# A change to a kernel

A Trainium2 kernel in raw Bass. Each change is traced through the code before it is run; then its result is given, and at the end why.

## The inputs

From the reference program:

~~~python
kernel_name = 'mk_macaron_d1_jaxref_r4_fe6fb5'
~~~

The reference program's inputs, by name, type and shape:

~~~text
L0_attn_u: float32 [2, 1024, 512]
L0_attn_W_in: float32 [2320, 512]
L0_attn_conv_w: float32 [1280, 1, 4]
L0_attn_conv_b: float32 [1280]
L0_attn_dt_bias: float32 [16]
L0_attn_A_log: float32 [16]
L0_attn_D: float32 [16]
L0_attn_norm_w: float32 [1024]
L0_attn_W_out: float32 [512, 1024]
L0_ffn_W_router: float32 [512, 8]
L0_ffn_We_gate: float32 [8, 512, 352]
L0_ffn_We_up: float32 [8, 512, 352]
L0_ffn_We_down: float32 [8, 352, 512]
L0_ffn_Ws_gate: float32 [512, 704]
L0_ffn_Ws_up: float32 [512, 704]
L0_ffn_Ws_down: float32 [704, 512]
~~~

## The kernel

This version passes the check below. Parts that the changes do not touch are left out, as marked.

~~~python
import concourse.bass as bass
from concourse import mybir
P = 128
D = 512
KD = D // P
TOK = 2048
NT = TOK // P
NB = 4
TB = NT // NB
BATCH = 2
BPB = NB // BATCH
TPB = NT // BATCH
NE = 8
FE = 352
NS = 2
NX = NE + NS
TOPK = 2
TS = 2 * P
NTL = (TOPK * TOK + NE * (TS - 1)) // TS
SJ = NS * NB // 2
JOBS = SJ + NTL + SJ
SETS = NS + NTL + NS
FCH = [(0, 128), (128, 128), (256, 96)]
NF = len(FCH)
HEADS = 16
HD = 64
DI = HEADS * HD
KI = DI // P
NCH = 10
TAPS = 4
WU = 256
NWU = 9
HG = 4
GH = HEADS // HG
EPS = 1e-5
ROUTE = 0.5
DECAY_FLOOR = -120.0
MASKED = -30000.0
HALVES = [(0, 0), (0, 1), (1, 0)]
LOG1P = [1.0 / (2 * k + 1) for k in range(1, 9)]
PLAN = ("ffn", "mixer", "ffn")
class Chain:
    def __init__(self, eng, sem):
        self.eng, self.sem, self.count, self.turn = eng, sem, 0, 0
    def mark(self, ins):
        ins.then_inc(self.sem, 1)
        self.count += 1
    def join(self):
        self.eng.wait_ge(self.sem, self.turn + self.count)
    def step(self, ins):
        self.mark(ins)
        self.join()
    def enter(self, i, per_turn):
        self.turn, self.start, self.per_turn = i * per_turn, self.count, per_turn
    def leave(self, turns):
        assert self.count - self.start == self.per_turn, self.count - self.start
        self.count += (turns - 1) * self.per_turn
        self.turn = 0
def program(nc, x, w_router, w_gate, w_up, w_down, w_in, w_dt, conv, heads, norm_w, w_out, out):
    routed_x = nc.dram_tensor("routed_x", (NTL * TS, D), mybir.dt.float32, kind="Internal").ap()
    routed_y = nc.dram_tensor("routed_y", (NTL * TS, D), mybir.dt.float32, kind="Internal").ap()
    F, R, B16, U32 = mybir.dt.float32, mybir.dt.float32r, mybir.dt.bfloat16, mybir.dt.uint32
    ACT, ALU, AX = mybir.ActivationFunctionType, mybir.AluOpType, mybir.AxisListType
    def sb(name, shape, dt=F):
        return nc.alloc_sbuf_tensor(name, shape, dt)
    def sem(name):
        return nc.alloc_semaphore(name)
    def each(ap, n):
        return ap.rearrange("p (a o) -> p a o", o=1).broadcast_to([P, ap.shape[1], n])
    def some(ap, n):
        return ap.rearrange("p (o a) -> p o a", o=1).broadcast_to([P, n, ap.shape[1]])
    X = sb("X", [P, NT, D])
# ... lines 73 to 80 left out
    zero = sb("zero", [P, 1])
# ... lines 82 to 113 left out
    def placer():
        at = [(arena + 63) // 64 * 64]
        def place(name, shape, dt=F):
            size = {F: 4, R: 4, U32: 4, B16: 2}[dt]
            for n in shape[1:]:
                size *= n
            t = nc.alloc_sbuf_tensor_at(name, shape, dt, offset=at[0])
            at[0] += (size + 63) // 64 * 64
            return t
        return place
# ... lines 124 to 134 left out
    XS = 2 * KD * D * 4
# ... lines 136 to 138 left out
    xn_at, xs0_at, xs1_at = (t[:].tensor.manual_sbuf_range[0] for t in (xn, xs0, xs1))
    zero_row = ff("zero_row", [P, D])
    xg = nc.alloc_sbuf_tensor_at("xg", [P, 2, 2, D], F, offset=xn_at)
    yg = nc.alloc_sbuf_tensor_at("yg", [P, 2, TOPK, D], F, offset=xn_at + 8 * D * 2)
    ys = nc.alloc_sbuf_tensor_at("ys", [P, 2, 2, D], F, offset=xs0_at)
    xgT = nc.alloc_sbuf_tensor_at("xgT", [P, 2, 2, KD, TS], R, offset=xs1_at)
    mx = placer()
    xb = mx("xb", [P, 2, KD, D], R)
    w_raw = mx("w_raw", [P, 2, KD, WU])
    w_hl = mx("w_hl", [P, 2, 2, KD, WU], R)
    wdt = mx("wdt", [P, KD, HEADS])
    wo = mx("wo", [P, 2, KI, D], R)
    xn_m = mx("xn_m", [P, 2, D])
    pre = mx("pre", [P, 2, TAPS - 1 + D])
    halo = mx("halo", [P, NCH, TAPS - 1])
    acc = mx("acc", [P, 2, D])
    xc = mx("xc", [P, NCH, D])
    zs = mx("zs", [P, TB, DI])
    S = mx("S", [P, DI])
    L = mx("L", [P, HEADS, P])
    xdt = mx("xdt", [P, DI])
    xw = mx("xw", [P, DI])
    xD = mx("xD", [P, DI])
    GB = mx("GB", [P, 2 * P])
    Bt = GB[:, P:2 * P]
    y = mx("y", [P, 2, DI])
    ysq = mx("ysq", [P, DI], B16)
    yT = mx("yT", [P, 2, KI, P], R)
    ssq = mx("ssq", [P, 2])
    rs = mx("rs", [P, 2])
    NQ = TB * HEADS
    d_x = mx("d_x", [P, NQ])
    d_e = mx("d_e", [P, NQ])
    d_z = mx("d_z", [P, NQ])
    d_q = mx("d_q", [P, NQ])
    d_p = mx("d_p", [P, NQ])
# ... lines 175 to 178 left out
    ecs = mx("ecs", [P, NQ])
    dec = mx("dec", [P, NQ])
    wd = mx("wd", [P, NQ])
    bank = [nc.alloc_psum_tensor(f"bank{i}", [P, 512], F) for i in range(8)]
# ... lines 183 to 188 left out
    READY = 6
# ... lines 190 to 249 left out
    m_dx = sem("m_dx")
    m_de = sem("m_de")
# ... lines 252 to 254 left out
    m_dec = sem("m_dec")
# ... lines 256 to 265 left out
    m_C = sem("m_C")
# ... lines 267 to 269 left out
    m_D = sem("m_D")
    m_Sd = sem("m_Sd")
    m_S = sem("m_S")
    m_E = sem("m_E")
    m_yi = sem("m_yi")
    m_yg = sem("m_yg")
# ... lines 276 to 282 left out
    m_zero = sem("m_zero")
    H0, LO0, DN0, Y0, ST0 = 2, 2, 2, 2, 1
    EVEN, ODD = (NTL + 1) // 2, NTL // 2
    def phase_counts(k):
        return PLAN[:k].count("ffn"), PLAN[:k].count("mixer")
    def wait_residual(eng, k):
        nf, nm = phase_counts(k)
        if k and PLAN[k - 1] == "ffn":
            eng.wait_ge(f_acc, nf * 2 * SJ * TB)
            eng.wait_ge(g_add, nf * TOPK * NT)
        elif k:
            eng.wait_ge(m_res, nm * NT)
    def loop_waits(eng, i):
        def after(s, n, each_turn, unit=1):
            if isinstance(n, int) and n <= 0:
                return
            eng.wait_ge(s, (i * each_turn + n) * unit)
        def settle(*sems):
            for s, each_turn in sems:
                eng.wait_ge(s, i * each_turn + each_turn)
        return after, settle
    block = nc.Block()
    with block:
# ... lines 306 to 332 left out
                def rows(j, q):
                    sp.dma_start(xg[:, q], routed_x[bass.ds(j * TS, TS), :].rearrange("(a p) n -> p a n", p=P))\
                        .then_inc(t_xg[q], 16)
# ... lines 336 to 383 left out
        def _(pool):
# ... lines 385 to 409 left out
            def rsqrt_ln(tiles, signal):
                n = tiles.stop - tiles.start
                own.step(pool.tensor_tensor(rstd[:, tiles], rstd[:, tiles], eps[:].broadcast_to([P, n]), ALU.add))
                pool.tensor_tensor(rstd[:, tiles], rstd[:, tiles], mhalf[:, 0:n], ALU.pow).then_inc(signal, 1)
# ... lines 414 to 416 left out
                def weights(piece, g, parity):
                    raw, hl = ((g_raw, g_hl), (u_raw, u_hl), (d_raw, d_hl))[piece]
                    pool.wait_ge(f_whi, g * 3 + (piece + 1))
                    if piece < 2:
                        pool.tensor_tensor(hl[:, parity, 1], raw[:], hl[:, parity, 0].bitcast(F), ALU.subtract)\
                            .then_inc(f_wlo, 1)
                    else:
                        fw = FE - 2 * P
                        pool.tensor_tensor(hl[:, parity, 1, 0:2], raw[:, 0:2], hl[:, parity, 0, 0:2].bitcast(F),
                                           ALU.subtract)
                        pool.tensor_tensor(hl[0:fw, parity, 1, 2], raw[0:fw, 2], hl[0:fw, parity, 0, 2].bitcast(F),
                                           ALU.subtract).then_inc(f_wlo, 1)
# ... lines 429 to 461 left out
                            weights(piece, g0 + NS + NTL + 1, 0)
                    if t >= 2:
                        pool.wait_ge(g_add, (nf * NT + t - 1) * TOPK)
                    for slot in range(TOPK):
                        pool.indirect_dma_start(yg[:, t % 2, slot], None, routed_y, slot_rows(slot * NT + t))\
                            .then_inc(g_y[t % 2], 16)
            def mixer(k):
                _, nm = phase_counts(k)
                wait_residual(pool, k)
                zeros3 = zero[:].broadcast_to([P, TAPS - 1])
                def turn(i):
                    after, settle = loop_waits(pool, i)
                    pool.tensor_tensor(S[:], zero[:].broadcast_to([P, DI]), zero[:].broadcast_to([P, DI]), ALU.add)\
                        .then_inc(m_zero, 1)
                    def unit_lo(w):
                        after(m_whi, w + 1, BPB * NWU)
                        pool.tensor_tensor(w_hl[:, w % 2, 1], w_raw[:, w % 2], w_hl[:, w % 2, 0].bitcast(F),
                                           ALU.subtract).then_inc(m_wlo, 1)
                    def halos(n, c):
                        after(m_conv, n - 1, BPB * NCH)
                        head = pre[:, c % 2, 0:TAPS - 1]
                        if j == 0:
                            pool.tensor_tensor(head, zeros3, zeros3, ALU.add).then_inc(m_hin, 1)
                        else:
                            after(m_hout, c + 1, NCH * (BPB - 1))
                            pool.tensor_tensor(head, halo[:, c], zeros3, ALU.add).then_inc(m_hin, 1)
                        if j < BPB - 1:
                            after(m_pre, n + 1, BPB * NCH)
                            pool.tensor_tensor(halo[:, c], pre[:, c % 2, D:D + TAPS - 1], zeros3, ALU.add)\
                                .then_inc(m_hout, 1)
                    def rms(n):
                        after(m_sq, n + 1, TPB)
                        it = slice(n % 2, n % 2 + 1)
                        own.step(pool.tensor_tensor(rs[:, it], ssq[:, it], by_di[:], ALU.mult))
                        own.step(pool.tensor_tensor(rs[:, it], rs[:, it], eps[:], ALU.add))
                        pool.tensor_tensor(rs[:, it], rs[:, it], mhalf[:, 0:1], ALU.pow).then_inc(m_rs, 1)
                    unit_lo(0)
                    for j in range(BPB):
                        for u in range(NWU):
                            w = j * NWU + u
                            if w + 1 < BPB * NWU:
                                unit_lo(w + 1)
                            if u < 5:
                                halos(j * NCH + 2 * u, 2 * u)
                                halos(j * NCH + 2 * u + 1, 2 * u + 1)
                            if u == 0 and j:
                                rms(j * TB - 1)
                        for q in range(TB):
                            n = j * TB + q
                            hq = slice(q * HEADS, (q + 1) * HEADS)
                            pool.wait_ge(l_var, i * TPB + (n + TB + 1))
                            rsqrt_ln(slice(q, q + 1), l_rstd)
                            after(m_xdt, n + 1, TPB)
                            after(m_dec, j + 1, BPB)
                            after(m_D, n, TPB)
                            pool.tensor_tensor(xw[:].rearrange("p (h d) -> p h d", d=HD),
                                               xdt[:].rearrange("p (h d) -> p h d", d=HD),
                                               each(wd[:, hq], HD), ALU.mult).then_inc(m_xw, 1)
                            if q >= 1:
                                rms(n - 1)
                            after(m_C, n + 1, TPB)
                            after(m_S, n, TPB)
                            pool.wait_ge(m_zero, i + 1)
                            pool.tensor_tensor(S[:].rearrange("p (h d) -> p h d", d=HD),
                                               S[:].rearrange("p (h d) -> p h d", d=HD),
                                               each(dec[:, hq], HD), ALU.mult).then_inc(m_Sd, 1)
                            after(m_yc, n + 1, TPB)
                            after(m_xD, n + 1, TPB)
                            pool.tensor_tensor(y[:, n % 2], y[:, n % 2], xD[:], ALU.add).then_inc(m_yd, 1)
                            after(m_yi, n + 1, TPB)
                            after(m_z, 8 * (j + 1), 8 * BPB)
                            pool.tensor_tensor(y[:, n % 2], y[:, n % 2], zs[:, q], ALU.mult).then_inc(m_yg, 1)
                    rms(TPB - 1)
                    settle((m_C, TPB), (m_S, TPB), (m_conv, BPB * NCH), (m_D, TPB))
                for q in range(TB):
                    pool.wait_ge(l_var, q + 1)
                    rsqrt_ln(slice(q, q + 1), l_rstd)
                with pool.Fori(0, BATCH) as i:
# ... lines 540 to 545 left out
        def _(act):
            act.wait_ge(s_const, 4 * 16)
            own = Chain(act, c_act)
            own.step(act.activation(negA[:], hp[:, HEADS:2 * HEADS], ACT.Exp))
            def split_hi(dst, src, signal):
                act.activation(dst, src, ACT.Copy).then_inc(signal, 1)
            def ffn(k):
# ... lines 553 to 555 left out
                def weights(piece, g, parity):
                    raw, hl, arrived, n = ((g_raw, g_hl, f_graw, 16), (u_raw, u_hl, f_uraw, 16),
                                           (d_raw, d_hl, f_draw, 32))[piece]
                    act.wait_ge(arrived, (g + 1) * n)
                    if piece < 2:
                        split_hi(hl[:, parity, 0], raw[:], f_whi)
                    else:
                        act.activation(hl[:, parity, 0, 0:2], raw[:, 0:2], ACT.Copy)
                        split_hi(hl[0:FE - 2 * P, parity, 0, 2], raw[0:FE - 2 * P, 2], f_whi)
# ... lines 565 to 576 left out
                act.wait_ge(n_sh, nf + 1)
                act.activation(r_b[:], r_a[:], ACT.Exp).then_inc(n_ex, 1)
                def chunk(job, c, par, width, before):
                    fw = FCH[c][1]
                    v = job * NF + c
                    act.wait_ge(f_gu, v + 1)
                    act.wait_ge(f_hlo, v - 1 + LO0)
                    act.activation(gate[0:fw, par, 0:width], bank[par][0:fw, 0:width], ACT.Silu).then_inc(f_silu, 1)
                    act.wait_ge(f_h, v + 1 + H0)
                    if c == 0 and before:
                        act.wait_ge(*before)
                    split_hi(hT[0:fw, 0, c, 0:width], gate[0:fw, par, 0:width], f_hhi)
                def x_hi(t, bk):
                    act.wait_ge(b_tp, nf * 2 * TB + t - 2 * TB + 1)
                    split_hi(xs[(t // TB + 1) % 2][:, 0, :, t % TB * P:(t % TB + 1) * P],
                             bank[bk][:].rearrange("p (c t) -> p c t", c=KD), b_hi)
                def rows_hi(j, q, banks):
                    for a in range(2):
                        act.wait_ge(t_tp, (j + nf * NTL) * 2 + (a + 1))
                        split_hi(xgT[:, q, 0, :, a * P:(a + 1) * P],
                                 bank[banks[a]][:].rearrange("p (c t) -> p c t", c=KD), t_hi)
                def results(j, q, before):
                    for a in range(2):
                        act.wait_ge(t_dn, (j + nf * NTL) * 2 + (a + 1 + DN0))
                        if a == 0:
                            act.wait_ge(t_st[q], before * 16 + ST0)
                        act.activation(ys[:, q, a], bank[4 + a][:], ACT.Copy).then_inc(t_y, 1)
                    act.wait_ge(t_y, (j + nf * NTL + 1) * 2 + Y0)
                    act.dma_start(routed_y[bass.ds(j * TS, TS), :].rearrange("(a p) n -> p a n", p=P), ys[:, q])\
                        .then_inc(t_st[q], 16)
# ... lines 607 to 648 left out
            def mixer(k):
# ... lines 650 to 655 left out
                def turn(i):
                    after, settle = loop_waits(act, i)
                    def unit_hi(w):
                        after(m_raw[w % 2], w // 2 + 1, BPB * NWU // 2, unit=16)
                        if w >= 2:
                            jj, u = divmod(w - 2, NWU)
                            if u < 5:
                                after(m_cp, jj * NCH + 2 * u + 2, BPB * NCH)
                            else:
                                after(m_zp, jj * 8 + (u - 5) * 2 + 2, 8 * BPB)
                        split_hi(w_hl[:, w % 2, 0], w_raw[:, w % 2], m_whi)
                    def conv_in(n, c):
                        b = bank[c % 2]
                        after(m_cp, n + 1, BPB * NCH)
                        after(m_conv, n - 1, BPB * NCH)
                        after(m_hout, min(n - 1, NCH), NCH * (BPB - 1))
                        act.activation(pre[:, c % 2, TAPS - 1:], b[:], ACT.Copy).then_inc(m_pre, 1)
                        after(m_xc, n - 1, BPB * NCH)
                        act.activation(acc[:, c % 2], b[:], ACT.Identity, bias=cw[:, c, TAPS:TAPS + 1],
                                       scale=cw[:, c, TAPS - 1:TAPS]).then_inc(m_pre2, 1)
                    def conv_out(n, c):
                        after(m_conv, n + 1, BPB * NCH)
                        act.activation(xc[:, c], acc[:, c % 2], ACT.Silu).then_inc(m_xc, 1)
                    def y_hi(n):
                        for half in range(2):
                            after(m_F, 2 * n + half + 1, 2 * TPB)
                            after(m_out, n, TPB)
                            split_hi(yT[:, 0, 4 * half:4 * half + 4],
                                     bank[6 + half][:].rearrange("p (c t) -> p c t", c=4), m_yhi)
                    def squares(n):
                        after(m_yg, n + 1, TPB)
                        after(m_rs, n - 1, TPB)
                        after(m_sq, n, TPB)
                        act.activation(ysq[:], y[:, n % 2], ACT.Square, accum_out=ssq[:, n % 2:n % 2 + 1]).then_inc(m_sq, 1)
                    unit_hi(0)
                    for j in range(BPB):
                        if j:
                            after(m_yg, j * TB, TPB)
                            after(m_D, j * TB, TPB)
                        for u in range(NWU):
                            w = j * NWU + u
                            if w + 1 < BPB * NWU:
                                unit_hi(w + 1)
                            if u < 5:
                                for c in (2 * u, 2 * u + 1):
                                    n = j * NCH + c
                                    conv_in(n, c)
                                    if c >= 1:
                                        conv_out(n - 1, c - 1)
                                if u == 0 and j:
                                    y_hi(j * TB - 1)
                                    squares(j * TB - 1)
                                if u == 3:
                                    after(m_dx, j + 1, BPB)
                                    act.activation(d_e[:], d_z[:], ACT.Exp).then_inc(m_de, 1)
                            else:
                                if u == 5:
                                    conv_out(j * NCH + NCH - 1, NCH - 1)
                                for half in range(2):
                                    n = j * 8 + (u - 5) * 2 + half
                                    after(m_zp, n + 1, 8 * BPB)
                                    act.activation(zs[:, 2 * half:2 * half + 2, (u - 5) * WU:(u - 4) * WU],
                                                   bank[6 + half][:].rearrange("p (q n) -> p q n", q=2),
                                                   ACT.Silu).then_inc(m_z, 1)
                        after(m_cs, j + 1, BPB)
                        after(m_ncs, j + 1, BPB)
                        cs, tot = bank[2][:, NQ:2 * NQ], bank[2][:, 2 * NQ:3 * NQ]
                        act.activation(ecs[:], cs, ACT.Exp)
                        act.activation(dec[:], tot, ACT.Exp)
                        act.activation(wd[:], d_p[:], ACT.Exp).then_inc(m_dec, 1)
                        for q in range(TB):
                            n = j * TB + q
                            for g in range(HG):
                                after(m_B, HG * n + g + 1, HG * TPB)
                                after(m_E, n, TPB)
                                for h in range(g * GH, (g + 1) * GH):
                                    ins = act.activation(L[:, h], bank[g % 2][:, (h % GH) * P:(h % GH + 1) * P], ACT.Exp,
                                                         bias=ncs[:, q * HEADS + h:q * HEADS + h + 1])
                                ins.then_inc(m_L, 1)
                                if g == 0:
                                    after(m_G, n + 1, TPB)
                                    after(m_D, n, TPB)
                                    after(m_M, HG * n, HG * TPB)
                                    act.activation(GB[:], bank[3][:, 0:2 * P], ACT.Copy).then_inc(m_Bt, 1)
# ... lines 740 to 758 left out
        def _(dve):
            own = Chain(dve, c_dve)
            def ln_stats(tiles, places, signal):
                for xt, s in zip(tiles, places):
                    own.mark(dve.bn_stats(stats[:, s, :], xt))
                own.join()
                dve.tensor_copy(spare[:], mhalf[:, 0:1])
                for s in places:
                    own.mark(dve.bn_aggr(mv[:, s, :], stats[:, s, :]))
                own.join()
                dve.tensor_copy(rstd[:, places[0]:places[-1] + 1],
                                mv[:, places[0]:places[-1] + 1, 1:2].rearrange("p t o -> p (t o)")).then_inc(signal, 1)
            def ln_scale(dst, xt, s):
                return dve.tensor_scalar(dst, xt, mv[:, s, 0:1], rstd[:, s:s + 1], ALU.subtract, ALU.mult)
            def lo_half(hl_lo, value, hl_hi, signal):
                dve.tensor_tensor(hl_lo, value, hl_hi.bitcast(F), ALU.subtract).then_inc(signal, 1)
            def ffn(k):
# ... lines 776 to 778 left out
                def block_stats(b):
                    if k == 0:
                        dve.wait_ge(s_x[b], 16)
                    tiles = range(b * TB, (b + 1) * TB)
                    ln_stats([X[:, t, :] for t in tiles], tiles, n_var)
# ... lines 784 to 790 left out
                def choose():
                    logits = bank[4][:, 0:NT * NE].rearrange("p (t e) -> p t e", e=NE)
                    dve.wait_ge(n_lg, (nf + 1) * NT)
                    own.step(dve.tensor_reduce(r_1[:], logits, AX.X, ALU.max))
                    dve.tensor_tensor(r_a[:], logits, each(r_1[:], NE), ALU.subtract).then_inc(n_sh, 1)
                    dve.wait_ge(n_ex, nf + 1)
                    own.step(dve.tensor_reduce(r_1[:], r_b[:], AX.X, ALU.add))
# ... lines 798 to 809 left out
                    own.step(dve.tensor_tensor(r_msk[:], some(iota[:, 0:NE], TOPK * NT),
                                               each(r_exp[:].rearrange("p s t -> p (s t)"), NE), ALU.is_equal))
                    dve.tensor_tensor(r_sum[:], r_msk[:, 0:NT], r_msk[:, NT:2 * NT], ALU.add).then_inc(n_msk, 1)
                def place_rows():
                    rank = bank[7][:, 0:NT * NE].rearrange("p (t e) -> p t e", e=NE)
# ... lines 815 to 835 left out
                def chunk(job, c, par, width):
                    fw = FCH[c][1]
                    v = job * NF + c
                    dve.wait_ge(f_silu, v + 1)
                    dve.tensor_tensor(gate[0:fw, par, 0:width], gate[0:fw, par, 0:width], bank[2 + par][0:fw, 0:width],
                                      ALU.mult).then_inc(f_h, 1)
                    dve.wait_ge(f_hhi, v + 1)
                    lo_half(hT[0:fw, 1, c, 0:width], gate[0:fw, par, 0:width], hT[0:fw, 0, c, 0:width], f_hlo)
                n_acc, n_add = [nf * 2 * SJ * TB], [nf * TOPK * NT]
                def residual_written():
                    dve.wait_ge(f_acc, n_acc[0])
                    dve.wait_ge(g_add, n_add[0])
                def add_shared(b):
                    for a in range(TB):
                        t = b * TB + a
                        dve.wait_ge(f_dn, n_acc[0] + 1)
                        residual_written()
                        dve.scalar_tensor_tensor(X[:, t, :], bank[4 + a][:], ROUTE, X[:, t, :], ALU.mult, ALU.add)\
                            .then_inc(f_acc, 1)
                        n_acc[0] += 1
                def add_routed(t):
                    dve.wait_ge(g_y[t % 2], (nf * NT // 2 + t // 2 + 1) * TOPK * 16)
                    for slot in range(TOPK):
                        residual_written()
                        dve.scalar_tensor_tensor(X[:, t, :], yg[:, t % 2, slot], r_val[:, slot, t:t + 1], X[:, t, :],
                                                 ALU.mult, ALU.add).then_inc(g_add, 1)
                        n_add[0] += 1
                def x_lo(t, bk):
                    dve.wait_ge(b_hi, nf * NT + t + 1)
                    lo_half(xs[(t // TB + 1) % 2][:, 1, :, t % TB * P:(t % TB + 1) * P],
                            bank[bk][:].rearrange("p (c t) -> p c t", c=KD),
                            xs[(t // TB + 1) % 2][:, 0, :, t % TB * P:(t % TB + 1) * P], b_lo1)
                def rows_lo(j, q, banks):
                    for a in range(2):
                        dve.wait_ge(t_hi, (j + nf * NTL) * 2 + (a + 1))
                        lo_half(xgT[:, q, 1, :, a * P:(a + 1) * P],
                                bank[banks[a]][:].rearrange("p (c t) -> p c t", c=KD),
                                xgT[:, q, 0, :, a * P:(a + 1) * P], t_lo)
# ... lines 874 to 884 left out
                def tile(j, q, last):
                    job = j + (j0 + SJ)
                    for c in range(NF):
                        chunk(job, c, (q * NF + c) % 2, TS)
                        if c == 0 and not last:
                            rows_lo(j + 1, (q + 1) % 2, (6, 7))
# ... lines 891 to 907 left out
            def mixer(k):
# ... lines 909 to 919 left out
                def turn(i):
                    after, settle = loop_waits(dve, i)
                    def heads_of(ap):
                        return ap.rearrange("p (h d) -> p h d", d=HD)
                    def y_lo(n):
                        for half in range(2):
                            after(m_yhi, 2 * n + half + 1, 2 * TPB)
                            lo_half(yT[:, 1, 4 * half:4 * half + 4],
                                    bank[6 + half][:].rearrange("p (c t) -> p c t", c=4),
                                    yT[:, 0, 4 * half:4 * half + 4], m_ylo)
                    def residual(n):
                        xt = X[:, bass.ds(i * TPB + n, 1), :].rearrange("p o n -> p (o n)")
                        after(m_out, n + 1, TPB)
                        after(m_rs, n + 1, TPB)
                        dve.scalar_tensor_tensor(xt, bank[2][:], rs[:, n % 2:n % 2 + 1], xt,
                                                 ALU.mult, ALU.add).then_inc(m_res, 1)
                    for j in range(BPB):
                        def conv(c):
                            n = j * NCH + c
                            after(m_pre2, n + 1, BPB * NCH)
                            after(m_hin, n + 1, BPB * NCH)
                            for tap in range(TAPS - 1):
                                ins = dve.scalar_tensor_tensor(acc[:, c % 2], pre[:, c % 2, tap:tap + D],
                                                               cw[:, c, tap:tap + 1], acc[:, c % 2], ALU.mult, ALU.add)
                                if tap < TAPS - 2:
                                    own.step(ins)
                            ins.then_inc(m_conv, 1)
                        def softplus():
                            three = lambda t: t[:].rearrange("p (q h) -> p q h", h=HEADS)
                            after(m_dtp, j + 1, BPB)
                            own.step(dve.tensor_tensor(three(d_x), bank[2][:, 0:NQ].rearrange("p (q h) -> p q h", h=HEADS),
                                                       some(hp[:, 0:HEADS], TB), ALU.add))
                            own.step(dve.tensor_scalar(d_q[:], d_x[:], -1.0, None, ALU.mult))
                            dve.tensor_tensor(d_z[:], d_x[:], d_q[:], ALU.min).then_inc(m_dx, 1)
                        def log1p():
                            three = lambda t: t[:].rearrange("p (q h) -> p q h", h=HEADS)
                            after(m_de, j + 1, BPB)
                            own.step(dve.tensor_scalar(d_q[:], d_e[:], 2.0, None, ALU.add))
                            own.step(dve.reciprocal(d_p[:], d_q[:]))
                            own.step(dve.tensor_tensor(d_z[:], d_e[:], d_p[:], ALU.mult))
                            own.step(dve.tensor_tensor(d_q[:], d_z[:], d_z[:], ALU.mult))
                            own.step(dve.tensor_scalar(d_p[:], d_q[:], LOG1P[-1], None, ALU.mult))
                            for c in reversed(LOG1P[:-1]):
                                own.step(dve.scalar_tensor_tensor(d_p[:], d_p[:], c, d_q[:], ALU.add, ALU.mult))
                            own.step(dve.scalar_tensor_tensor(d_p[:], d_p[:], 1.0, d_z[:], ALU.add, ALU.mult))
                            own.step(dve.tensor_scalar(d_x[:], d_x[:], 0.0, None, ALU.max))
                            own.step(dve.scalar_tensor_tensor(dts[:], d_p[:], 2.0, d_x[:], ALU.mult, ALU.add))
                            own.step(dve.tensor_tensor(three(d_a), three(dts), some(negA[:], TB), ALU.mult))
                            own.step(dve.tensor_scalar(d_a[:], d_a[:], -1.0, DECAY_FLOOR, ALU.mult, ALU.max))
                            own.step(dve.tensor_copy(aparts[:, 0], d_a[:]))
                            own.step(dve.tensor_tensor(d_q[:], d_a[:], aparts[:, 0], ALU.subtract))
                            own.step(dve.tensor_copy(aparts[:, 1], d_q[:]))
                            own.step(dve.tensor_tensor(d_a[:], d_q[:], aparts[:, 1], ALU.subtract))
                            dve.tensor_copy(aparts[:, 2], d_a[:]).then_inc(m_ap, 1)
                        for c in range(NCH):
                            conv(c)
                            if j and c == 0:
                                y_lo(j * TB - 1)
                            if j and c == 3:
                                residual(j * TB - 1)
                            if c == 6:
                                softplus()
                            if c == 8:
                                log1p()
                        after(m_cs, j + 1, BPB)
                        own.step(dve.tensor_scalar(ncs[:], bank[2][:, NQ:2 * NQ], -1.0, None, ALU.mult))
                        dve.tensor_tensor(d_p[:], bank[2][:, 2 * NQ:3 * NQ], ncs[:], ALU.add).then_inc(m_ncs, 1)
                        for q in range(TB):
                            n = j * TB + q
                            hq = slice(q * HEADS, (q + 1) * HEADS)
                            HB = HEADS // 2
                            nxt = i * TPB + (n + TB)
                            if j == BPB - 1:
                                nxt = dve.snap(nxt % NT)
                            x_next = X[:, bass.ds(nxt, 1), :].rearrange("p o n -> p (o n)")
                            ln_stats([x_next], [q], l_var)
                            for half in range(2):
                                hs = slice(half * DI // 2, (half + 1) * DI // 2)
                                after(m_xt, 2 * n + half + 1, 2 * TPB)
                                if half == 0:
                                    after(m_xw, n, TPB)
                                    after(m_E, n, TPB)
                                ins = dve.tensor_tensor(heads_of(xdt[:, hs]), heads_of(bank[4 + half][:]),
                                                        each(dts[:, q * HEADS + half * HB:q * HEADS + (half + 1) * HB], HD),
                                                        ALU.mult)
                                if half == 0:
# ... lines 1006 to 1019 left out
                            dve.wait_ge(l_tp, i * TPB + (n + TB - 1))
                            ln_scale(xn_m[:, q % 2], x_next, q).then_inc(l_xn, 1)
                            after(m_Bt, n + 1, TPB)
                            for g in range(HG):
# ... lines 1024 to 1026 left out
                            if q >= 1:
                                residual(n - 1)
                            after(m_C, n + 1, TPB)
                            after(m_dec, j + 1, BPB)
                            after(m_F, 2 * (n - 1), 2 * TPB)
                            after(m_sq, n - 1, TPB)
                            for half in range(2):
                                hs = slice(half * DI // 2, (half + 1) * DI // 2)
                                ins = dve.tensor_tensor(heads_of(y[:, n % 2, hs]), heads_of(bank[6 + half][:]),
                                                        each(ecs[:, q * HEADS + half * HB:q * HEADS + (half + 1) * HB], HD),
                                                        ALU.mult)
                                if half == 0:
                                    own.mark(ins)
                            ins.then_inc(m_yc, 1)
                            dve.wait_ge(l_hi, i * TPB + (n + TB + 1))
                            lo_half(xb[:, 1, :, q * P:(q + 1) * P], bank[3][:].rearrange("p (c t) -> p c t", c=KD),
                                    xb[:, 0, :, q * P:(q + 1) * P], l_lo)
                            after(m_D, n + 1, TPB)
                            after(m_Sd, n + 1, TPB)
                            own.mark(dve.tensor_tensor(S[:, 0:DI // 2], S[:, 0:DI // 2], bank[4][:], ALU.add))
                            dve.tensor_tensor(S[:, DI // 2:DI], S[:, DI // 2:DI], bank[5][:], ALU.add).then_inc(m_S, 1)
                            after(m_E, n + 1, TPB)
                            after(m_yd, n + 1, TPB)
                            own.mark(dve.tensor_tensor(y[:, n % 2, 0:DI // 2], y[:, n % 2, 0:DI // 2], bank[6][:],
                                                       ALU.add))
                            dve.tensor_tensor(y[:, n % 2, DI // 2:DI], y[:, n % 2, DI // 2:DI], bank[7][:], ALU.add)\
                                .then_inc(m_yi, 1)
                    y_lo(TPB - 1)
                    residual(TPB - 1)
                    settle((m_xw, TPB), (m_yd, TPB), (m_E, TPB), (m_F, 2 * TPB), (m_sq, TPB), (m_out, TPB),
                           (m_yg, TPB), (l_tp, TPB))
                for q in range(TB):
                    ln_stats([X[:, q, :]], [q], l_var)
                for q in range(TB + 1):
                    if q < TB:
                        dve.wait_ge(l_rstd, q + 1)
                        if q >= 2:
                            dve.wait_ge(l_tp, q - 1)
                        ln_scale(xn_m[:, q % 2], X[:, q, :], q).then_inc(l_xn, 1)
                    if q >= 1:
                        dve.wait_ge(l_hi, q)
# ... lines 1068 to 1083 left out
        def _(pe):
# ... lines 1085 to 1091 left out
                def transpose(bk, src, signal):
                    for c in range(KD):
                        ins = pe.transpose(bank[bk][:, c * P:(c + 1) * P], src[:, c * P:(c + 1) * P], ident[:])
                    ins.then_inc(signal, 1)
                def logits(t):
                    pe.wait_ge(n_cp, nf * NT + t + 1)
                    for c in range(KD):
                        ins = pe.matmul(bank[4][:, t * NE:(t + 1) * NE], tmpT[:, t % 2, c * P:(c + 1) * P], wr[:, c],
                                        start=(c == 0), stop=(c == KD - 1))
                    ins.then_inc(n_lg, 1)
# ... lines 1102 to 1110 left out
                def ranks():
                    pe.wait_ge(n_msk, nf + 1)
                    rank = bank[7][:, 0:NT * NE]
                    pe.matmul(rank, stri_b[:], r_sum[:].rearrange("p t e -> p (t e)"), start=True, stop=False)
                    for t in range(NT - 1):
                        pe.matmul(bank[7][:, (t + 1) * NE:NT * NE].rearrange("p (t e) -> p t e", e=NE), ones_b[:],
                                  some(r_sum[:, t], NT - 1 - t), start=False, stop=(t == NT - 2))
                    for t in range(NT):
                        ins = pe.matmul(bank[7][:, NT * NE:NT * NE + NE], ones_b[:], r_sum[:, t],
                                        start=(t == 0), stop=(t == NT - 1))
                    ins.then_inc(n_rank, 1)
                def gate_up(job, c, par, wpar, x_of, width):
                    f0, fw = FCH[c]
                    v = job * NF + c
                    pe.wait_ge(f_h, v - 1 + H0)
                    for w, dst in ((g_hl, bank[par]), (u_hl, bank[2 + par])):
                        n = 0
                        for kc in range(KD):
                            for hw, hx in HALVES:
                                ins = pe.matmul(dst[0:fw, 0:width], w[:, wpar, hw, kc, f0:f0 + fw], x_of(hx, kc),
                                                start=(n == 0), stop=(n == 3 * KD - 1))
                                n += 1
                    ins.then_inc(f_gu, 1)
                def down(job, c, wpar, tiles, free, signal):
                    fw = FCH[c][1]
                    pe.wait_ge(f_hlo, job * NF + (c + 1) + LO0)
                    for a in range(tiles):
                        if c == 0:
                            free(a)
                        for m, (hh, hw) in enumerate(HALVES):
                            ins = pe.matmul(bank[4 + a][:], hT[0:fw, hh, c, a * P:(a + 1) * P], d_hl[0:fw, wpar, hw, c],
                                            start=(c == 0 and m == 0), stop=(c == NF - 1 and m == 2))
                        if c == NF - 1:
                            ins.then_inc(signal, 1)
# ... lines 1145 to 1161 left out
                    def free(a):
                        if job == 0 and a == 3:
                            pe.wait_ge(n_slot, 2 * nf + 2)
                        if job:
                            pe.wait_ge(f_acc, n_acc + (job - 1) * TB + a + 1)
# ... lines 1167 to 1192 left out
                    def free(a):
                        pe.wait_ge(t_y, (j + nf * NTL - 1) * 2 + (a + 1 + Y0))
# ... lines 1195 to 1213 left out
                    def free(a):
                        if job:
                            pe.wait_ge(f_acc, n_acc + (SJ + job - 1) * TB + a + 1)
                        elif a < 2:
                            pe.wait_ge(t_y, (nf + 1) * NTL * 2 + Y0)
                        else:
                            pe.wait_ge(b_lo1, nf * 2 * TB + TB)
# ... lines 1221 to 1227 left out
            def mixer(k):
# ... lines 1229 to 1231 left out
                def turn(i):
                    after, settle = loop_waits(pe, i)
                    def y_features(n):
                        after(m_yg, n + 1, TPB)
                        for half in range(2):
                            for c in range(4):
                                ins = pe.transpose(bank[6 + half][:, c * P:(c + 1) * P],
                                                   y[:, n % 2, (4 * half + c) * P:(4 * half + c + 1) * P], ident[:])
                            ins.then_inc(m_F, 1)
                    def project(n):
                        if n % TB == 0:
                            after(m_dec, n // TB + 1, BPB)
                        after(m_res, n, TPB)
                        m = 0
                        for half in range(2):
                            after(m_ylo, 2 * n + half + 1, 2 * TPB)
                            for c in range(4 * half, 4 * half + 4):
                                for hy, hw in HALVES:
                                    ins = pe.matmul(bank[2][:], yT[:, hy, c], wo[:, hw, c],
                                                    start=(m == 0), stop=(m == 3 * KI - 1))
                                    m += 1
                        ins.then_inc(m_out, 1)
                    for j in range(BPB):
# ... lines 1255 to 1308 left out
                        ins.then_inc(m_cs, 1)
                        def decays(n, q, g):
                            if q == 0 and g < 2:
                                after(m_pre2, (j + 1) * NCH, BPB * NCH)
                            else:
                                after(m_L, HG * n + g - 1, HG * TPB)
                            dst = bank[g % 2]
                            pe.matmul(dst[:].rearrange("p (h t) -> p h t", h=GH), ident_b[:], some(mask_b[:], GH),
                                      start=True, stop=False)
                            for h in range(GH):
                                col = q * HEADS + g * GH + h
                                for p in range(3):
                                    ins = pe.matmul(dst[:, h * P:(h + 1) * P],
                                                    aparts[:, p, col:col + 1].broadcast_to([P, P]), tri_b[:],
                                                    start=False, stop=(h == GH - 1 and p == 2))
                            ins.then_inc(m_B, 1)
                        for q in range(TB):
                            n = j * TB + q
                            tt = slice(q * P, (q + 1) * P)
                            decays(n, q, 0)
                            decays(n, q, 1)
                            if q == 0:
                                after(m_xc, (j + 1) * NCH, BPB * NCH)
                            after(m_Bt, n, TPB)
                            pe.wait_ge(l_lo, i * TPB + (n + TB))
                            pe.matmul(bank[3][:, 0:P], xc[:, 0, tt], xc[:, 1, tt], start=True, stop=True)
                            pe.transpose(bank[3][:, P:2 * P], xc[:, 0, tt], ident[:]).then_inc(m_G, 1)
                            after(m_S, n, TPB)
                            for half in range(2):
                                for c in range(4):
                                    ins = pe.transpose(bank[4 + half][:, c * P:(c + 1) * P],
                                                       xc[:, 2 + 4 * half + c, tt], ident[:])
                                ins.then_inc(m_xt, 1)
                            if q >= 1:
                                y_features(n - 1)
                            decays(n, q, 2)
                            decays(n, q, 3)
                            if q >= 1:
                                project(n - 1)
                            pe.wait_ge(m_zero, i + 1)
                            after(m_yi, n, TPB)
                            after(m_ylo, 2 * n, 2 * TPB)
                            if q == 0:
                                after(m_z, 8 * (j + 1), 8 * BPB)
                            for half in range(2):
                                ins = pe.matmul(bank[6 + half][:], xc[:, 1, tt], S[:, half * 512:(half + 1) * 512],
                                                start=True, stop=True)
                            ins.then_inc(m_C, 1)
                            pe.wait_ge(l_xn, i * TPB + (n + TB + 1))
                            after(m_Bt, n + 1, TPB)
                            for c in range(KD):
                                ins = pe.transpose(bank[3][:, c * P:(c + 1) * P], xn_m[:, q % 2, c * P:(c + 1) * P],
                                                   ident[:])
                            ins.then_inc(l_tp, 1)
                            after(m_xw, n + 1, TPB)
                            after(m_xD, n + 1, TPB)
                            for half in range(2):
                                ins = pe.matmul(bank[4 + half][:], Bt, xw[:, half * 512:(half + 1) * 512],
                                                start=True, stop=True)
                            ins.then_inc(m_D, 1)
                            after(m_yc, n + 1, TPB)
                            for g in range(HG):
                                after(m_M, HG * n + g + 1, HG * TPB)
                                for h in range(g * GH, (g + 1) * GH):
                                    ins = pe.matmul(bank[6 + h // 8][:, (h % 8) * HD:(h % 8 + 1) * HD], L[:, h],
                                                    xdt[:, h * HD:(h + 1) * HD], start=True, stop=True)
                            ins.then_inc(m_E, 1)
                    y_features(TPB - 1)
# ... lines 1377 to 1394 left out
    def by_rows(w, rows=P):
        k = w.shape[-2] // rows
        return np.moveaxis(w.reshape(*w.shape[:-2], k, rows, w.shape[-1]), -3, -2)
    def experts(routed, shared):
        half = shared.shape[1] // NS
        return np.concatenate([routed, shared.reshape(D, NS, half).transpose(1, 0, 2)])
# ... lines 1401 to 1421 left out
def kernel(**inputs):
# ... lines 1423 to 1427 left out
    for name, a in arrange(inputs).items():
        a = np.ascontiguousarray(a)
        arrays[f"in_{name}"] = a
        args.append(nc.dram_tensor(f"in_{name}", a.shape, mybir.dt.from_np(a.dtype), kind="ExternalInput").ap())
    out = nc.dram_tensor("out", (P, NT, D), mybir.dt.float32, kind="ExternalOutput").ap()
# ... lines 1433 to 1436 left out
~~~

## The check

Each version is built for the chip and then run in the instruction-level simulator with its race detector on. The run must end, and the outputs must be finite and agree with the reference within bounds. A version can fail by a data race, a semaphore race, a deadlock, NaN or inf, wrong values, a read of memory that it has not written, or a refusal by the build. The simulator fills memory that was never written with NaN and refuses most reads of bytes that still belong to an earlier tile.

## Change 1, to the kernel above

~~~diff
--- before.py
+++ after.py
@@ -148,13 +148,13 @@
     w_hl = mx("w_hl", [P, 2, 2, KD, WU], R)
     wdt = mx("wdt", [P, KD, HEADS])
     wo = mx("wo", [P, 2, KI, D], R)
-    xn_m = mx("xn_m", [P, 2, D])
     pre = mx("pre", [P, 2, TAPS - 1 + D])
     halo = mx("halo", [P, NCH, TAPS - 1])
     acc = mx("acc", [P, 2, D])
+    xn_m = acc
     xc = mx("xc", [P, NCH, D])
     zs = mx("zs", [P, TB, DI])
-    S = mx("S", [P, DI])
+    S = mx("S", [P, 2, DI])
     L = mx("L", [P, HEADS, P])
     xdt = mx("xdt", [P, DI])
     xw = mx("xw", [P, DI])
@@ -471,7 +471,7 @@
                 zeros3 = zero[:].broadcast_to([P, TAPS - 1])
                 def turn(i):
                     after, settle = loop_waits(pool, i)
-                    pool.tensor_tensor(S[:], zero[:].broadcast_to([P, DI]), zero[:].broadcast_to([P, DI]), ALU.add)\
+                    pool.tensor_tensor(S[:, 0], zero[:].broadcast_to([P, DI]), zero[:].broadcast_to([P, DI]), ALU.add)\
                         .then_inc(m_zero, 1)
                     def unit_lo(w):
                         after(m_whi, w + 1, BPB * NWU)
@@ -511,20 +511,20 @@
                             hq = slice(q * HEADS, (q + 1) * HEADS)
                             pool.wait_ge(l_var, i * TPB + (n + TB + 1))
                             rsqrt_ln(slice(q, q + 1), l_rstd)
+                            after(m_dec, j + 1, BPB)
+                            after(m_C, n, TPB)
+                            after(m_S, n, TPB)
+                            pool.wait_ge(m_zero, i + 1)
+                            pool.tensor_tensor(S[:, (n + 1) % 2].rearrange("p (h d) -> p h d", d=HD),
+                                               S[:, n % 2].rearrange("p (h d) -> p h d", d=HD),
+                                               each(dec[:, hq], HD), ALU.mult).then_inc(m_Sd, 1)
                             after(m_xdt, n + 1, TPB)
-                            after(m_dec, j + 1, BPB)
                             after(m_D, n, TPB)
                             pool.tensor_tensor(xw[:].rearrange("p (h d) -> p h d", d=HD),
                                                xdt[:].rearrange("p (h d) -> p h d", d=HD),
                                                each(wd[:, hq], HD), ALU.mult).then_inc(m_xw, 1)
                             if q >= 1:
                                 rms(n - 1)
-                            after(m_C, n + 1, TPB)
-                            after(m_S, n, TPB)
-                            pool.wait_ge(m_zero, i + 1)
-                            pool.tensor_tensor(S[:].rearrange("p (h d) -> p h d", d=HD),
-                                               S[:].rearrange("p (h d) -> p h d", d=HD),
-                                               each(dec[:, hq], HD), ALU.mult).then_inc(m_Sd, 1)
                             after(m_yc, n + 1, TPB)
                             after(m_xD, n + 1, TPB)
                             pool.tensor_tensor(y[:, n % 2], y[:, n % 2], xD[:], ALU.add).then_inc(m_yd, 1)
@@ -689,9 +689,6 @@
                         act.activation(ysq[:], y[:, n % 2], ACT.Square, accum_out=ssq[:, n % 2:n % 2 + 1]).then_inc(m_sq, 1)
                     unit_hi(0)
                     for j in range(BPB):
-                        if j:
-                            after(m_yg, j * TB, TPB)
-                            after(m_D, j * TB, TPB)
                         for u in range(NWU):
                             w = j * NWU + u
                             if w + 1 < BPB * NWU:
@@ -700,6 +697,8 @@
                                 for c in (2 * u, 2 * u + 1):
                                     n = j * NCH + c
                                     conv_in(n, c)
+                                    if c == 1:
+                                        after(m_D, j * TB, TPB)
                                     if c >= 1:
                                         conv_out(n - 1, c - 1)
                                 if u == 0 and j:
@@ -711,6 +710,7 @@
                             else:
                                 if u == 5:
                                     conv_out(j * NCH + NCH - 1, NCH - 1)
+                                    after(m_yg, j * TB, TPB)
                                 for half in range(2):
                                     n = j * 8 + (u - 5) * 2 + half
                                     after(m_zp, n + 1, 8 * BPB)
@@ -977,10 +977,9 @@
                                 y_lo(j * TB - 1)
                             if j and c == 3:
                                 residual(j * TB - 1)
-                            if c == 6:
+                            if c == NCH - 2:
                                 softplus()
-                            if c == 8:
-                                log1p()
+                        log1p()
                         after(m_cs, j + 1, BPB)
                         own.step(dve.tensor_scalar(ncs[:], bank[2][:, NQ:2 * NQ], -1.0, None, ALU.mult))
                         dve.tensor_tensor(d_p[:], bank[2][:, 2 * NQ:3 * NQ], ncs[:], ALU.add).then_inc(m_ncs, 1)
@@ -1043,8 +1042,9 @@
                                     xb[:, 0, :, q * P:(q + 1) * P], l_lo)
                             after(m_D, n + 1, TPB)
                             after(m_Sd, n + 1, TPB)
-                            own.mark(dve.tensor_tensor(S[:, 0:DI // 2], S[:, 0:DI // 2], bank[4][:], ALU.add))
-                            dve.tensor_tensor(S[:, DI // 2:DI], S[:, DI // 2:DI], bank[5][:], ALU.add).then_inc(m_S, 1)
+                            new = S[:, (n + 1) % 2]
+                            own.mark(dve.tensor_tensor(new[:, 0:DI // 2], new[:, 0:DI // 2], bank[4][:], ALU.add))
+                            dve.tensor_tensor(new[:, DI // 2:DI], new[:, DI // 2:DI], bank[5][:], ALU.add).then_inc(m_S, 1)
                             after(m_E, n + 1, TPB)
                             after(m_yd, n + 1, TPB)
                             own.mark(dve.tensor_tensor(y[:, n % 2, 0:DI // 2], y[:, n % 2, 0:DI // 2], bank[6][:],
@@ -1339,9 +1339,9 @@
                                     ins = pe.transpose(bank[4 + half][:, c * P:(c + 1) * P],
                                                        xc[:, 2 + 4 * half + c, tt], ident[:])
                                 ins.then_inc(m_xt, 1)
+                            decays(n, q, 2)
                             if q >= 1:
                                 y_features(n - 1)
-                            decays(n, q, 2)
                             decays(n, q, 3)
                             if q >= 1:
                                 project(n - 1)
@@ -1351,7 +1351,7 @@
                             if q == 0:
                                 after(m_z, 8 * (j + 1), 8 * BPB)
                             for half in range(2):
-                                ins = pe.matmul(bank[6 + half][:], xc[:, 1, tt], S[:, half * 512:(half + 1) * 512],
+                                ins = pe.matmul(bank[6 + half][:], xc[:, 1, tt], S[:, n % 2, half * 512:(half + 1) * 512],
                                                 start=True, stop=True)
                             ins.then_inc(m_C, 1)
                             pe.wait_ge(l_xn, i * TPB + (n + TB + 1))
~~~

### Trace

1. The diff, in order.
- Tiles: `xn_m` loses its own [P,2,D] space and becomes `acc`. `S` grows to [P,2,DI].
- Pool, start of `turn`: `m_zero` now fills only `S[:, 0]`.
- Pool, q loop: the decay moves ahead of `xw`, reads `S[:, n % 2]`, writes `S[:, (n + 1) % 2]`, and waits `m_C` for n instead of n+1.
- ACT: the waits on `m_yg` and `m_D` at the head of each j are removed. `m_D` returns at c == 1 before `conv_out`, and `m_yg` returns at u == 5 after the last `conv_out`.
- DVE: `softplus()` moves from c == 6 to c == NCH - 2 = 8. `log1p()` moves from c == 8 to after the loop.
- DVE: the state add goes to `S[:, (n + 1) % 2]`, banks 4 and 5.
- PE: `decays(n, q, 2)` comes before `y_features(n - 1)`. The `m_C` matmul reads `S[:, n % 2]`.

2. Space. `xn_m` took 2·512·4 = 4096 bytes per partition. `S` goes from 4096 to 8192. The net growth of the mixer arena is 0, and every size is a multiple of 64, so padding does not change.

3. `xn_m = acc`, from conv phase to q phase. Can `ln_scale(xn_m[:, q % 2], ...)` overwrite `acc` while ACT still reads it in `conv_out`? DVE waits `after(m_xt, 2 * n + half + 1, ...)` before the write. PE reaches the `m_xt` transposes only past `after(m_xc, (j + 1) * NCH, ...)` at q = 0. All ten `conv_out` reads are therefore complete, and that line closes it.

4. The same alias, the other way. ACT writes `acc[:, 0]` in `conv_in` for c = 0 of j = 1, which held `xn_m` for q = 2; c = 1 hits q = 3. Do the PE transposes still read there? `conv_in` waits `m_cp`, a PE increment of the next unit. The Trainium skill (tensor engine) states that matmuls start and complete in program order, so the `l_tp` transposes of j = 0 are finished. The unit code that raises `m_cp` is left out; its place in the j body follows from the printed frame around it.

5. Two copies of `S`. TPB = 16/2 = 8.
- n = 0: Pool waits `m_zero` ≥ i+1, reads S0, writes S1. PE reads S0 and DVE adds into S1 after `m_Sd` ≥ 1.
- n = 1: Pool waits `m_C` ≥ 1 and `m_S` ≥ 1, reads S1 and writes S0. The PE read of S0 at n = 0 is covered by `m_C` ≥ 1.
- n = 7: reads S1, writes S0. The next turn zeroes S0 after `settle((m_C, TPB), (m_S, TPB), ...)`.

Is Pool's own earlier read ordered before its later write of the same half? `m_Sd` leads to DVE's `m_S`, and Pool waits on `m_S`. The parity is right at the turn boundary because 8 is even. This part holds.

6. `dec` read earlier on Pool. `after(m_dec, j + 1, BPB)` stands before the decay, and the later `wd` read follows it on Pool too. Before ACT rewrites `dec` for j = 1 it waits `m_ncs`, and DVE raises that only after its `after(m_Sd, n + 1, TPB)` of n = 3. Closed.

7. Moved ACT waits. `xc[:, 0]` of j = 1 is written by `conv_out` only after `m_D` ≥ 4, and the PE readers of `xc` (`m_G`, `m_xt`, `m_C`) all precede `m_D` on PE. `zs` is written after `m_yg` ≥ 4, which covers Pool's reads. With j = 0 both calls return because n <= 0, as the old `if j` did, leaving earlier turns to the settling code (left out for ACT).

8. `softplus` at c == 8. Which ACT line consumes `m_dx`? The unchanged ACT body has
`if u == 3:` / `after(m_dx, j + 1, BPB)` / `act.activation(d_e[:], d_z[:], ACT.Exp).then_inc(m_de, 1)`.
Each u < 5 does `for c in (2 * u, 2 * u + 1): ... conv_in(n, c)`. The diff does not touch the `u == 3` test.

9. First turn, i = 0, j = 0, ACT:
- u = 0: `conv_in` 0, 1, so `m_pre2` = 2.
- u = 1: `m_pre2` = 4.
- u = 2: `m_pre2` = 6.
- u = 3: `conv_in` 6, 7, so `m_pre2` = 8, then a wait for `m_dx` ≥ 1.
- u = 4, with `conv_in(8, 8)` and `conv_in(9, 9)`, lies behind that wait in the same stream.

10. The same turn, DVE. `conv(0)` to `conv(7)` need `m_pre2` ≥ 1 to 8, which arrive. At c = 8 the loop calls `conv(8)` first, and its first line is `after(m_pre2, n + 1, BPB * NCH)` with n = 8: `m_pre2` ≥ 9. Only after `conv(8)` does `if c == NCH - 2: softplus()` run, which ends in `.then_inc(m_dx, 1)`.

Can anything else raise either semaphore? In the printed code `m_pre2` is raised only by `conv_in` on ACT, and `m_dx` only by `softplus`. ACT holds at `m_dx` = 0 wanting 1, and DVE holds at `m_pre2` = 8 wanting 9. Each increment stands behind the other's wait in one instruction stream.

11. Was the former order sound by the same count? With `softplus` at c == 6, DVE needed `m_pre2` ≥ 7, which ACT raises at u = 3 before its `m_dx` wait. The move by two channels crosses exactly that point, so the cycle is new.

12. `log1p` after the loop. It waits `m_de`, which is never raised in this cycle; its new position adds no second cycle.

13. PE order. `decays(n, q, 2)` waits `m_L` ≥ 4n + 1, which ACT raises for g = 0 after `m_B`, independent of `y_features`. It writes bank 0, while `y_features` writes banks 6 and 7. No conflict shows.

14. Weighing. The alias and the doubled `S` are ordered by the `m_xt`/`m_xc` and `m_C`/`m_S` waits. The ACT and DVE cycle is certain on every schedule, in the first j of the first mixer turn, before any q-loop access of the new `S` or of the in-turn alias. No operand changed engine or memory in a way the build would refuse. The forecast is a run that stops with ACT waiting on `m_dx` and DVE on `m_pre2`.

Verdict before the run: it deadlocks (chance of passing: 2 in 100).

### Result

The version deadlocked.

~~~text
DeadlockException: Deadlock detected!
simulate(): machine quiescent with 43 timeline(s) still parked — deadlock:
  core 0 I-1055: parked on SemWait { wait: SyncWait { sync_type: semaphore, id: 168, ant_name: Some("m_whi"), wait_mode: sem_ge_reg, wait_value: None, wait_reg: Some("Pool_tmp_1052") }, receive_overhead_ns: 35 }
  core 0 I-11382: parked on SemWait { wait: SyncWait { sync_type: semaphore, id: 169, ant_name: Some("m_wlo"), wait_mode: sem_ge_reg, wait_value: None, wait_reg: Some("SP_tmp_341") }, receive_overhead_ns: 0 }
  core 0 I-2380: parked on SemWait { wait: SyncWait { sync_type: semaphore, id: 178, ant_name: Some("m_dx"), wait_mode: sem_ge_reg, wait_value: None, wait_reg: Some("Activation_tmp_2377") }, receive_overhead_ns: 8 }
  core 0 I-4322: parked on SemWait { wait: SyncWait { sync_type: semaphore, id: 172, ant_name: Some("m_pre2"), wait_mode: sem_ge_reg, wait_value: None, wait_reg: Some("DVE_tmp_4319") }, receive_overhead_ns: 11 }
  core 0 I-7798: parked on SemWait { wait: SyncWait { sync_type: semaphore, id: 169, ant_name: Some("m_wlo"), wait_mode: sem_ge_reg, wait_value: None, wait_reg: Some("PE_tmp_7795") }, receive_overhead_ns: 29 }
[cut]
~~~

## Trying a fix

Step 10 found this fault: Activation's parked wait on `m_dx` and DVE's on `m_pre2` are its cycle; the cut message prints register names, not counts. The wait must follow `conv_in(8, 8)`. Moving it to `u == 4` keeps `softplus` at channel 8; restoring channel 6 would undo that.

~~~diff
--- before.py
+++ after.py
@@ -705,5 +705,5 @@
                                     y_hi(j * TB - 1)
                                     squares(j * TB - 1)
-                                if u == 3:
+                                if u == 4:
                                     after(m_dx, j + 1, BPB)
                                     act.activation(d_e[:], d_z[:], ACT.Exp).then_inc(m_de, 1)
~~~

At `u == 4` ACT has issued `conv_in` 8 and 9, so `m_pre2` reaches 10 in the first unit. DVE then passes `conv(8)` and raises `m_dx`; `conv_out(8)` needs only `m_conv` 9, which precedes `softplus`. `log1p` still finds `m_de` raised once per j. No count or size changes. The deadlock hid the q-loop accesses of the doubled `S` and the in-turn `acc` alias; their printed orders hold, leaving the omitted PE and phase-boundary lines as the risk. Chance of passing: 83 in 100.

The patched version passed the check.

The run confirms that the deadlock is gone; the patched version was not run on a chip. The patch cures the fault, keeps `softplus` at channel 8 and gives up the place of the `Exp` ahead of `conv_in` 8 and 9. The forecast's "`m_pre2` reaches 10 in the first unit" is false: the ten `conv_in` calls span `u` = 0 to 4 of the first j.

## Why change 1 failed

The rule comes from the code: two engines deadlock when the increment that each one still owes the other stands, in its own instruction stream, behind its wait for the other's. With `softplus` at channel 6, the increments that DVE needed came ahead of ACT's wait in program order.

A chip would hang too (not run); the Trainium skill's page on debugging hangs names unsatisfiable semaphore waits as a cause.

The trace in hindsight. The forecast before the run was right, and by the real cause. Steps 8 to 11 decided it.

Step 2 is false where it says "every size is a multiple of 64": `pre` takes 2·515·4 = 4120 bytes and `ssq` 8. The sizes that changed, 4096 and 8192, are multiples, so the zero net growth stands.

Step 5 gives a wrong reason where it says that the parity holds "because 8 is even": `n` restarts at 0 in each turn and Pool zeroes `S[:, 0]` first, so an odd `TPB` would do as well. Its conclusion stands.

Step 4 leans on left-out lines for where `m_cp` is raised, and step 7 for ACT's settling. The deadlock run says nothing about the in-turn alias or the q-loop accesses of the doubled `S`; the patched version keeps both and passes the check with them.

To carry over. When a producer is moved later in its stream, count which increments its new position needs, and check that none of them stands, directly or through other engines, behind a wait on the producer's own signal.
